# A change to a kernel

A Trainium2 kernel in raw Bass. Each change is traced through the code before it is run; then its result is given, and at the end why.

## The inputs

The reference program's inputs, by name, type and shape:

~~~text
x: float32 [64, 256, 256]
adj: int32 [256, 256]
L0_gnn_mlp1_w: float32 [256, 512]
L0_gnn_mlp1_b: float32 [512]
L0_gnn_mlp2_w: float32 [512, 256]
L0_gnn_mlp2_b: float32 [256]
L0_gnn_W_fc: float32 [512, 512]
L0_gnn_a_fc: float32 [1024, 1]
L0_gnn_W_hand: float32 [256, 256]
L0_gnn_a_hand: float32 [512, 1]
L0_ffn_attention_mask: float32 [8, 1, 1, 4096]
L0_ffn_wr: float32 [256, 1]
L0_ffn_br: float32 [1]
L0_ffn_w1: float32 [256, 1024]
L0_ffn_b1: float32 [1024]
L0_ffn_w2: float32 [1024, 256]
L0_ffn_b2: float32 [256]
L1_gnn_W: float32 [256, 256]
L1_gnn_a: float32 [512, 1]
L1_ffn_W_in: float32 [256, 1160]
L1_ffn_conv_w: float32 [640, 4]
L1_ffn_conv_b: float32 [640]
L1_ffn_dt_bias: float32 [8]
L1_ffn_A_log: float32 [8]
L1_ffn_D: float32 [8]
L1_ffn_norm_w: float32 [512]
L1_ffn_W_out: float32 [512, 256]
L1_ffn_W_lin: float32 [256, 256]
L1_ffn_b_lin: float32 [256]
~~~

## The kernel

This version passes the check below. Parts that the changes do not touch are left out, as marked.

~~~python
from contextlib import ExitStack
import numpy as np
import concourse.bass as bass
from concourse import mybir
ALU = mybir.AluOpType
ACT = mybir.ActivationFunctionType
F32 = mybir.dt.float32
I32 = mybir.dt.int32
AX_X = mybir.AxisListType.X
P = 128
# ... lines 11 to 24 stand in the diff
    root = np.sqrt(nodes)
    return [float(c) for c in np.polynomial.polynomial.polyfit(nodes, np.arctanh(root) / root, degree)]
def gnn_ffn_mamba_kernel(nc, x, adj, mlp1_w, mlp1_b, mlp2_w, mlp2_b, W_fc, a_fc, W_hand, a_hand,
                         wr, br, w1, b1, w2, b2, gW, ga, W_in, conv_w, conv_b, dt_bias, A_log, D_skip,
                         norm_w, W_out, W_lin, b_lin, out):
    B, N, D = x.shape
    H = mlp1_w.shape[1]
    F = w1.shape[1]
    DI = W_out.shape[0]
    NH = D_skip.shape[0]
    HD = DI // NH
    DS = (conv_w.shape[0] - DI) // 2
    TAPS = conv_w.shape[1]
    U = N // P
    KD = D // P
    KH = H // P
    KF = F // P
    KI = DI // P
    KX = KI + 1
    TOPK = max(1, int(0.5 * N)) - 1
    PAD = TAPS - 1
# ... lines 46 to 49 left out
    with ExitStack() as ctx:
        def sb(name, shape, dt=F32):
            return ctx.enter_context(nc.sbuf_tensor(name, shape, dt))
# ... lines 53 to 64 left out
        c_route = sb("c_route", [P, 1])
# ... lines 66 to 75 left out
        n_col = sb("n_col", [P, KI])
        w_comb = sb("w_comb", [P, KI, D])
        c_lin = sb("c_lin", [P, D])
# ... lines 79 to 85 stand in the diff
        epsilon = sb("epsilon", [P, U])
        hold_cols = sb("hold_cols", [P, 4])
# ... lines 88 to 90 left out
        mask0 = sb("mask0", [P, U, N])
# ... lines 92 to 99 left out
        var = {k: sb(f"var_{k}", [P, U]) for k in "aqgm"}
        rstd = {k: sb(f"rstd_{k}", [P, U]) for k in "aqgm"}
# ... lines 102 to 123 stand in the diff
        sc = {k: sb(f"sc_{k}", [P, U, N]) for k in "bg"}
        nmax = {k: sb(f"nmax_{k}", [P, U]) for k in "bg"}
# ... lines 126 to 133 left out
        v1 = ue["b"]
        wrow = sb("wrow", [P, N])
# ... lines 136 to 143 stand in the diff
        selT = sb("selT", [P, KD, P])
        ga_ = sb("ga_", [P, KF, P])
# ... lines 146 to 148 left out
        xs = sb("xs", [P, U, D])
        bc_in = sb("bc_in", [P, PAD + N])
# ... lines 151 to 158 stand in the diff
        dt_w = [sb(f"dt_w{i}", [P, U * NH]) for i in range(14)]
# ... lines 160 to 173 left out
        ysq = th[:, 0:KI, :]
        yss = sb("yss", [P, N])
# ... lines 176 to 180 left out
        A0, A1, A2 = bank("A0"), bank("A1"), bank("A2")
        Q0, Q1 = bank("Q0"), bank("Q1")
        M0, M1, M2 = bank("M0"), bank("M1"), bank("M2")
        def two(b):
            return b[:, :].rearrange("p (u n) -> p u n", u=2)
        def rows1(half, u, extra=0):
            return (A0, A1)[u][:, 0:D + extra] if half == 0 else A2[:, u * D:(u + 1) * D]
# ... lines 188 to 205 stand in the diff
        cum_stored = sem("cum_stored")
# ... lines 207 to 209 left out
        setup_sem = [sem(f"setup{i}") for i in range(5)]
# ... lines 211 to 218 stand in the diff
        w_lin_s = xdt[:, :, 0:D]
        a_log_s = dt_a[:, 0:NH]
        with nc.Block() as setup:
            loads = []
# ... lines 223 to 236 left out
            for at, start, width in ((Z0, 0, DI), (DT0, DI + XBC, NH), (X0, DI, XBC)):
                loads.append((w_in[:, :, at:at + width],
                              W_in[:, start:start + width].rearrange("(k p) n -> p k n", p=P)))
# ... lines 240 to 246 stand in the diff
            loads.append((a_gat_b[:, 0, :], ga.rearrange("n o -> o n").partition_broadcast(P)
                          .rearrange("q o n -> q (o n)")))
            loads.append((w_route[:], row(wr.rearrange("n o -> (n o)"))))
# ... lines 250 to 270 left out
            def _(pool):
# ... lines 272 to 278 stand in the diff
                nc.gpsimd.memset(twos[:], 2.0)
# ... lines 280 to 285 stand in the diff
                                        pattern=[[-1, P]], channel_multiplier=1)
                nc.gpsimd.affine_select(out=causal[:, 0:N], in_=causal[:, 0:N], compare_op=ALU.is_ge, fill=0.0,
# ... lines 288 to 294 stand in the diff
                nc.gpsimd.memset(slot[:, TOPK:], -1.0).then_inc(PL, 1)
            @setup.vector
            def _(v):
                n = [0]
                def done(ins):
                    n[0] += 1
                    ins.then_inc(DV, 1)
                def settle():
                    v.wait_ge(DV, n[0])
                v.wait_ge(LD, 16 * len(loads))
# ... lines 305 to 321 left out
                for half in range(2):
                    for t in range(KH):
                        attend(w_fc[:, t, :, 0:D], w_fc[:, t, 0, D + half:D + half + 1],
                               a_fc_b[:, half, :].rearrange("p (a n) -> p a n", n=D), p1[:])
                    for w, a_b in ((w_hand, a_hand_b), (w_gat, a_gat_b)):
                        for t in range(KD):
# ... lines 328 to 334 stand in the diff
                    done(nc.vector.tensor_scalar(a_row[:, u, :], dt_e[:, 0:NH], -1.0, None, ALU.mult))
                for m in range(KD):
# ... lines 337 to 339 left out
                v.wait_ge(PEs, KD + 1)
                for t in range(KI):
                    done(nc.vector.tensor_scalar(w_comb[:, t, :], (M0, M1)[t // 2][:, (t % 2) * D:(t % 2 + 1) * D],
# ... lines 343 to 349 stand in the diff
                nc.scalar.activation(dt_e[:, 0:NH], a_log_s, ACT.Exp).then_inc(AC, 1)
            @setup.tensor
            def _(pe):
                pe.wait_ge(LD, 16 * len(loads))
# ... lines 354 to 359 left out
                pe.wait_ge(DV, DV_TURNED)
# ... lines 361 to 382 left out
        def parts(name, step, count):
            return {f"{name}.{i}": lambda b, i=i: step(b, i) for i in range(count)}
        def nth(b, per, i):
            return b * per - (per - i)
        def before(eng, semaphore, b):
            if not (isinstance(b, int) and b < 2):
                eng.wait_ge(semaphore, b - 1)
# ... lines 390 to 463 left out
                nc.gpsimd.tensor_scalar(dt8[:], dt[:], 0.125, None, ALU.mult).then_inc(S["da_ready"], 1)
# ... lines 465 to 472 left out
                nc.gpsimd.tensor_tensor(rms[:], ms[:], power[:], ALU.pow).then_inc(S["rms_ready"], 1)
# ... lines 474 to 479 left out
        def _(act):
            def evac_T(k, src):
                def step(b):
                    act.wait_ge(S[f"{k}_xT_ps"], b)
                    nc.scalar.copy(xT[k][:], two(src)).then_inc(S[f"{k}_xT"], 1)
                return step
            def a_mlp1(b):
                for ps, i, m0 in ((A1, 1, 0), (A2, 2, 2)):
                    act.wait_ge(S["o1_ps"], nth(b, 2, i))
                    for m in (m0, m0 + 1):
                        last = nc.scalar.activation(o1T[:, m, :], ps[:, (m - m0) * N:(m - m0 + 1) * N], ACT.Relu,
                                                    bias=c_mlp1[:, m:m + 1])
                last.then_inc(S["o1_ready"], 1)
# ... lines 493 to 499 stand in the diff
                nc.scalar.activation(bcol[:], gcol[:], ACT.Exp)
# ... lines 501 to 524 stand in the diff
                    last = nc.scalar.activation(o2T[:, m, :], A1[:, m * N:(m + 1) * N], ACT.Relu,
                                                bias=c_mlp2[:, m:m + 1])
                last.then_inc(S["o2_ready"], 1)
# ... lines 528 to 547 left out
            def elu_exp(k, ps):
                def step(b):
                    act.wait_ge(S[f"{k}_y_ps"], b)
                    act.wait_ge(S[f"{k}_rr"], b)
                    for u in range(U):
                        last = nc.scalar.activation(ea[k][:, u, :], two(ps)[:, u, :], ACT.Exp, bias=-1.0,
                                                    scale=rr[k][:, u:u + 1])
                    last.then_inc(S[f"{k}_ea"], 1)
                return step
            def b_elu_b(b):
                act.wait_ge(S["b_ea"], b)
                nc.scalar.activation(eb["b"][:], ea["b"][:], ACT.Relu, bias=1.0, scale=-1.0).then_inc(S["b_eb"], 1)
                act.wait_ge(S["b_eb"], b)
                nc.scalar.activation(ec[:], eb["b"][:], ACT.Exp, scale=-1.0).then_inc(S["b_ec"], 1)
            def g_elu(b):
                act.wait_ge(S["g_y_ps"], b)
                act.wait_ge(S["g_rr"], b)
                for u in range(U):
                    last = nc.scalar.activation(ue["g"][:, u, :], two(Q1)[:, u, :], ACT.Copy,
                                                scale=rr["g"][:, u:u + 1])
# ... lines 568 to 573 stand in the diff
                act.wait_ge(S["sel_ps"], b)
                nc.scalar.copy(pickT[:], Q0[:, 0:N])
                nc.scalar.copy(selT[:], Q0[:, N:].rearrange("p (k r) -> p k r", k=KD)).then_inc(S["sel_ready"], 1)
            def q_gelu_a(b):
                act.wait_ge(S["ga_ready"], b)
                nc.scalar.activation(gsq[:], ga_[:], ACT.Square).then_inc(S["gsq_ready"], 1)
            def q_gelu_c(b):
                act.wait_ge(S["gq_ready"], b)
                nc.scalar.activation(gt[:], gq[:], ACT.Tanh, scale=GELU_SCALE * GELU_CUBE).then_inc(S["gt_ready"], 1)
            def first_tap(k, src):
                return nc.scalar.activation(acc[:, k, :], src, ACT.Identity, bias=c_conv[:, k:k + 1],
                                            scale=w_conv[:, k, PAD:PAD + 1])
            def m_xbc_a(b):
                before(act, S["xc_ready"], b)
                act.wait_ge(S["xbc_ps"], nth(b, 3, 1))
# ... lines 589 to 619 left out
            def m_decay(b, i):
                act.wait_ge(S["cumcol_ready"], b)
                act.wait_ge(cum_spread, 16 * b)
                if not (isinstance(b, int) and b < 2):
                    act.wait_ge(S["y_ps"], nth(b, 2, 0))
                dec, columns = ((dec0, cumB), (dec1, cumB[:, :, P:]))[i]
                for h in range(NH):
                    last = nc.scalar.activation(dec[:, h, :], columns[:, h, :], ACT.Relu, bias=cumcol[:, i, h:h + 1],
                                                scale=-1.0)
                last.then_inc(S["fall_ready"], 1)
                act.wait_ge(S["fall_ready"], nth(b, 2, i + 1))
                nc.scalar.activation(dec[:], dec[:], ACT.Exp, scale=-1.0)                    .then_inc(S[("dec0_ready", "dec1_ready")[i]], 1)
            def m_gated(b):
                act.wait_ge(S["yg_ready"], nth(b, 2, 2))
# ... lines 634 to 640 stand in the diff
                q_route=q_route, q_gather=q_gather, q_gelu_a=q_gelu_a, q_gelu_c=q_gelu_c,
                m_xbc_a=m_xbc_a, m_xbc_b=m_xbc_b, m_dt_exp=m_dt_exp, m_silu=m_silu, m_z=m_z,
                **parts("m_decay", m_decay, 2), m_xrow=m_xrow, m_gated=m_gated))
        @block.vector
        def _(v):
            def stats(k, src, ready):
                def step(b):
# ... lines 648 to 651 left out
                    v.wait_ge(S[f"{k}_stats"], nth(b, 2, 1))
# ... lines 653 to 657 left out
            def norm(k, src):
                def step(b):
                    v.wait_ge(S[f"{k}_rstd"], nth(b, 2, 2))
                    for u in range(U):
                        last = nc.vector.tensor_scalar(xn[k][:, u, :], src[:, u, :], mv[k][:, u, 0:1],
                                                       rstd[k][:, u:u + 1], ALU.subtract, ALU.mult)
                    last.then_inc(S[f"{k}_xn"], 1)
# ... lines 665 to 671 stand in the diff
                    last = nc.vector.tensor_copy(f1[:, u, :], (A0, A1)[u][:, D:D + 2])
                last.then_inc(S["f1_ready"], 1)
            def a_maxima(b):
                v.wait_ge(S["fb_ps"], b)
                nc.vector.tensor_reduce(top[:], A2[:, N:2 * N], AX_X, ALU.max).then_inc(S["top_ready"], 1)
                v.wait_ge(S["top_ready"], b)
                nc.vector.tensor_scalar(arg[:], A2[:, 0:N], top[:, 0:1], 1.0 - ALPHA, ALU.add, ALU.mult)\
# ... lines 679 to 684 stand in the diff
                    .then_inc(S["args_ready"], 1)
            def a_probs(b):
                v.wait_ge(S["low_ready"], b)
                for u in range(U):
# ... lines 689 to 715 stand in the diff
                    for u in range(U):
                        last = nc.vector.tensor_copy(fc[k][:, u, :], banks[u][:, D:D + 2])
                    last.then_inc(S[f"{k}_fc"], 1)
                return step
            def mask(k, ps, m):
                def step(b):
                    v.wait_ge(S[f"{k}_fb_ps"], b)
                    for u in range(U):
                        last = nc.vector.scalar_tensor_tensor(out=sc[k][:, u, :], in0=m[:, u, :],
                                                              scalar=fc[k][:, u, 0:1], in1=ps[:, N:2 * N],
                                                              op0=ALU.add, op1=ALU.add)
                    last.then_inc(S[f"{k}_sc"], 1)
                return step
# ... lines 729 to 759 left out
            def b_x1(b):
                v.wait_ge(S["b_ue"], b)
                v.wait_ge(S["res_ps"], b)
                nc.vector.scalar_tensor_tensor(out=v1[:, :, :].rearrange("p u d -> p (u d)"), in0=A1[:, :], scalar=-1.0,
                                               in1=ue["b"][:, :, :].rearrange("p u d -> p (u d)"), op0=ALU.add,
                                               op1=ALU.add).then_inc(S["v1_ready"], 1)
# ... lines 766 to 768 left out
                nc.vector.scalar_tensor_tensor(out=x1[:], in0=v1[:], scalar=0.0, in1=x0[:], op0=ALU.max, op1=ALU.add)\
                    .then_inc(S["x1_ready"], 1)
            def g_x3(b):
                v.wait_ge(S["g_ue"], b)
                before(v, S["x3b_ready"], b)
                nc.vector.scalar_tensor_tensor(out=x3[:], in0=ue["g"][:], scalar=-1.0, in1=x2[:], op0=ALU.add,
                                               op1=ALU.add).then_inc(S["x3_ready"], 1)
            def q_route(b):
                v.wait_ge(S["q_xn"], b)
                for u in range(U):
                    last = nc.vector.scalar_tensor_tensor(out=(junk, wrow)[u][:], in0=xn["q"][:, u, :], scalar=1.0,
# ... lines 780 to 805 stand in the diff
                last.then_inc(S["pick_ready"], 1)
            def q_gelu_a(b):
                for i, ps, k in ((1, Q0, 0), (2, Q1, KF // 2)):
                    v.wait_ge(S["up_ps"], nth(b, 2, i))
# ... lines 810 to 812 left out
            def q_gelu_b(b):
# ... lines 814 to 816 left out
            def q_ffn2(b):
# ... lines 818 to 830 left out
            def m_conv_b(b, i):
# ... lines 832 to 835 left out
                for part, tiles in ((1, ((4, None),)), (2, ((0, M2[:, 0:N]), (1, M2[:, N:]))),
                                    (3, ((2, M0[:, 0:N]), (3, M0[:, N:])))):
                    if i == 0:
                        v.wait_ge(S["acc_ready"], nth(b, 3, part))
# ... lines 840 to 845 left out
            def m_silu(b):
                v.wait_ge(S["th_ready"], b)
# ... lines 848 to 856 stand in the diff
                before(v, S["dec1_ready"], b)
                nc.vector.tensor_tensor_scan(cumT[0:NH, :], ones[0:NH, :], M1[0:NH, 0:N], 0.0, ALU.mult, ALU.add)\
                    .then_inc(S["cumT_ready"], 1)
            def m_cum_col(b):
# ... lines 861 to 863 left out
            def m_cb(b):
                v.wait_ge(S["cb_ps"], b)
                nc.vector.tensor_tensor(cb[:], M1[:, 0:N + P], causal[:], ALU.mult).then_inc(S["cb_ready"], 1)
            def m_dt(b):
# ... lines 868 to 882 left out
            def m_y(b, i):
                v.wait_ge(S["y_ps"], nth(b, 2, i + 1))
# ... lines 885 to 888 left out
                last.then_inc(S["ysum"], 1)
                v.wait_ge(S["ysum"], nth(b, 2, i + 1))
                half = yg[:, 2 * i:2 * i + 2, :]
# ... lines 892 to 899 stand in the diff
                    .then_inc(S["ms_ready"], 1)
            def m_out(b):
                v.wait_ge(S["out_ps"], b)
                v.wait_ge(S["rms_ready"], b)
                v.wait_ge(S["x3b_ready"], b)
# ... lines 905 to 907 left out
                last.then_inc(S["x4_ready"], 1)
            turns(nc.vector, "vector", dict(
# ... lines 910 to 921 stand in the diff
                m_cum_col=m_cum_col, m_cb=m_cb, m_gate=m_gate,
                **parts("m_mix", m_mix, 2), **parts("m_y", m_y, 2), m_dt=m_dt, m_sq=m_sq, m_ms=m_ms, m_out=m_out))
        @block.tensor
        def _(pe):
            def spread_column(row, column):
                return nc.tensor.transpose(row, column.to_broadcast([P, P]), ident[:])
# ... lines 928 to 948 left out
            def a_fc(b, i):
                pe.wait_ge(S["o1_ready"], b)
                half = 1 - i
# ... lines 952 to 957 left out
            def a_bcast(b):
                pe.wait_ge(S["f1_ready"], b)
                pe.wait_ge(S["h1_b"], b)
                for half in range(2):
# ... lines 962 to 986 stand in the diff
                                                z1T[:, k, :], start=(k == 0), stop=(k == KH - 1))
                last.then_inc(S["o2_ps"], 1)
# ... lines 989 to 1123 left out
            def m_y(b, i):
# ... lines 1125 to 1135 left out
                last.then_inc(S["y_ps"], 1)
            def m_ss(b):
                pe.wait_ge(S["yss_ready"], b)
                for u in range(U):
                    last = nc.tensor.matmul(M1[:, u:u + 1], yss[:, u * P:(u + 1) * P], ones[:, 0:1], start=True, stop=True)
                last.then_inc(S["ss_ps"], 1)
            def m_out(b):
                pe.wait_ge(S["yg_ready"], nth(b, 2, 2))
                for u in range(U):
                    for c in range(KI):
                        last = nc.tensor.matmul(M2[:, u * D:(u + 1) * D], yg[:, c, u * P:(u + 1) * P], w_comb[:, c, :],
                                                start=(c == 0), stop=(c == KI - 1))
                last.then_inc(S["out_ps"], 1)
# ... lines 1149 to 1155 stand in the diff
                g_att=att("g", Q1), q_route=q_route, q_gather=q_gather, **parts("q_ffn1", q_ffn1, 2),
                q_ffn2=q_ffn2, q_scatter=q_scatter, m_xbc_a=m_xbc_a, m_xbc_b=m_xbc_b, m_z=m_z, m_da=m_da,
                m_cum_col=m_cum_col, m_cb=m_cb, m_xrow=m_xrow, **parts("m_y", m_y, 2), m_dt=m_dt, m_ss=m_ss, m_out=m_out))
# ... lines 1159 to 1162 left out
def kernel(**inputs):
# ... lines 1164 to 1169 left out
    for name in _INS:
        a = _np.ascontiguousarray(inputs[name])
        arrays[f"in_{name}"] = a
        args.append(nc.dram_tensor(f"in_{name}", a.shape, _mybir.dt.from_np(a.dtype), kind="ExternalInput").ap())
    args.append(nc.dram_tensor("out_0", inputs["x"].shape, F32, kind="ExternalOutput").ap())
# ... lines 1175 to 1177 left out
~~~

## The check

Each version is built for the chip and then run in the instruction-level simulator with its race detector on. The run must end, and the outputs must be finite and agree with the reference within bounds. A version can fail by a data race, a semaphore race, a deadlock, NaN or inf, wrong values, a read of memory that it has not written, or a refusal by the build. The simulator fills memory that was never written with NaN and refuses most reads of bytes that still belong to an earlier tile.

## Change 1, to the kernel above

~~~diff
--- before.py
+++ after.py
@@ -11,14 +11,15 @@
 EPS = 1e-5
 ALPHA = 0.2
 NEG = 9.0e15
+LEAST = 2.0 ** -126
 GELU_CUBE = 0.044715
 GELU_SCALE = 0.7978845608028654
 STEPS = {
-    "tensor": [('a_fc.0', 1), ('a_fc.1', 1), ('q_gather', 2), ('a_bcast', 1), ('g_pturn', 3), ('q_ffn1.0', 2), ('m_cb', 4), ('m_xrow', 4), ('g_att', 3), ('a_att.0', 1), ('a_att.1', 1), ('m_y.0', 4), ('m_y.1', 4), ('a_uturn', 1), ('q_ffn1.1', 2), ('a_mlp2', 1), ('m_out', 4), ('b_proj', 1), ('m_turn', 3), ('m_ss', 4), ('b_bcast', 1), ('m_dt', 3), ('m_z', 3), ('q_ffn2', 2), ('b_pturn', 1), ('b_res', 1), ('q_scatter', 2), ('b_att', 1), ('m_xbc_a', 3), ('m_xbc_b', 3), ('m_da', 3), ('g_turn', 2), ('a_turn', 0), ('m_cum_col', 3), ('g_proj', 2), ('a_mlp1.0', 0), ('g_bcast', 2), ('a_mlp1.1', 0), ('q_route', 1)],
-    "scalar": [('m_xbc_a', 3), ('g_turn', 2), ('a_turn', 0), ('m_xbc_b', 3), ('g_proj', 2), ('a_mlp1', 0), ('q_route', 1), ('m_decay.0', 3), ('m_silu', 3), ('g_exp', 2), ('q_gather', 1), ('a_fcol', 0), ('g_pturn', 2), ('a_factors', 0), ('m_xrow', 3), ('m_decay.1', 3), ('a_att', 0), ('a_elu_b', 0), ('g_elu', 2), ('g_att', 2), ('a_mlp2', 0), ('q_gelu_a', 1), ('m_gated', 3), ('m_turn', 2), ('b_proj', 0), ('q_gelu_c', 1), ('m_z', 2), ('m_dt_exp', 2), ('b_exp', 0), ('b_pturn', 0), ('b_att', 0), ('b_elu_b', 0)],
-    "vector": [('a_probs', 1), ('m_mix.0', 4), ('a_att', 1), ('m_mix.1', 4), ('a_elu_c', 1), ('g_elu_b', 3), ('a_uturn', 1), ('m_y.0', 4), ('m_y.1', 4), ('g_x3', 3), ('m_stats', 3), ('q_gelu_a', 2), ('m_norm', 3), ('b_proj', 1), ('q_gelu_b', 2), ('m_sq', 4), ('m_ms', 4), ('m_out', 4), ('b_mask', 1), ('q_ffn2', 2), ('b_lrelu', 1), ('b_max', 1), ('a_stats', 0), ('m_dt', 3), ('m_gate', 3), ('q_scatter', 2), ('b_pturn', 1), ('q_x2', 2), ('g_stats', 2), ('g_norm', 2), ('b_elu_c', 1), ('b_x1', 1), ('a_norm', 0), ('m_scan', 3), ('q_stats', 1), ('m_conv_b.0', 3), ('g_proj', 2), ('q_norm', 1), ('m_cum_col', 3), ('q_route', 1), ('g_mask', 2), ('m_conv_b.1', 3), ('q_route_col', 1), ('m_conv_b.2', 3), ('g_lrelu', 2), ('q_rank', 1), ('g_max', 2), ('a_fc', 0), ('a_fcol', 0), ('m_silu', 3), ('a_maxima', 0), ('g_pturn', 2), ('m_cb', 3)],
-    "gpsimd": [('a_norm', 0), ('m_da', 3), ('q_norm', 1), ('m_xrow', 3), ('q_turn', 1), ('m_turn', 3), ('m_norm', 2), ('m_rms', 3), ('m_dt_log', 2), ('g_norm', 1)],
-    "sync": [('a_load', 0), ('m_spread', 3), ('a_residual', 0), ('m_store', 3)],
+    "tensor": [('q_gather', 3), ('b_att', 2), ('m_cum_col', 5), ('q_ffn1.0', 3), ('b_res', 2), ('q_ffn1.1', 3), ('a_mlp1.0', 1), ('a_mlp1.1', 1), ('m_xrow', 5), ('m_cb', 5), ('a_fc.0', 1), ('a_fc.1', 1), ('q_ffn2', 3), ('a_bcast', 1), ('a_spread', 1), ('m_turn', 4), ('q_scatter', 3), ('m_y.0', 5), ('m_y.1', 5), ('a_att.0', 1), ('g_turn', 3), ('a_att.1', 1), ('g_proj', 3), ('m_out', 5), ('g_bcast', 3), ('m_ss', 5), ('m_dt', 4), ('q_route', 2), ('a_mlp2', 1), ('m_z', 4), ('g_pturn', 3), ('b_proj', 1), ('m_xbc_a', 4), ('b_bcast', 1), ('m_xbc_b', 4), ('m_da', 4), ('a_turn', 0), ('g_att', 3), ('b_pturn', 1)],
+    "vector": [('g_stats', 4), ('a_probs', 2), ('g_norm', 4), ('m_y.0', 6), ('m_y.1', 6), ('q_norm', 3), ('g_proj', 4), ('m_sq', 6), ('q_route', 3), ('a_elu_c', 2), ('g_mask', 4), ('m_ms', 6), ('g_lrelu', 4), ('m_dt', 5), ('a_norm', 1), ('g_max', 4), ('m_out', 6), ('q_rank', 3), ('m_gate', 5), ('b_proj', 2), ('b_mask', 2), ('b_lrelu', 2), ('b_max', 2), ('g_pturn', 4), ('m_scan', 5), ('m_conv_b.0', 5), ('b_pturn', 2), ('m_conv_b.1', 5), ('g_elu_b', 4), ('m_conv_b.2', 5), ('m_cum_col', 5), ('b_elu_c', 2), ('b_x1', 2), ('q_gelu_a', 3), ('m_silu', 5), ('g_x3', 4), ('q_stats', 2), ('a_stats', 0), ('q_gelu_b', 3), ('m_stats', 4), ('m_cb', 5), ('a_fc', 1), ('m_norm', 4), ('q_ffn2', 3), ('m_mix.0', 5), ('a_fcol', 1), ('m_mix.1', 5), ('q_scatter', 3), ('a_maxima', 1), ('a_sums', 1), ('a_spread', 1), ('q_x2', 3)],
+    "scalar": [('a_att', 1), ('m_gated', 5), ('a_elu_b', 1), ('g_proj', 3), ('q_route', 2), ('m_dt_exp', 4), ('g_exp', 3), ('a_mlp2', 1), ('m_z', 4), ('b_proj', 1), ('g_pturn', 3), ('m_xbc_a', 4), ('m_xbc_b', 4), ('b_exp', 1), ('g_att', 3), ('b_pturn', 1), ('g_elu', 3), ('q_gather', 2), ('b_att', 1), ('b_elu_b', 1), ('a_turn', 0), ('m_silu', 4), ('q_gelu_a', 2), ('a_mlp1', 0), ('m_decay.0', 4), ('q_gelu_c', 2), ('m_decay.1', 4), ('m_xrow', 4), ('a_factors', 0), ('a_sums', 0), ('a_low', 0), ('a_fcol', 0), ('g_turn', 2), ('m_turn', 3)],
+    "gpsimd": [('a_norm', 0), ('q_norm', 2), ('g_norm', 3), ('q_turn', 2), ('m_rms', 5), ('m_dt_log', 4), ('m_da', 4), ('m_turn', 4), ('m_norm', 3), ('m_xrow', 4)],
+    "sync": [('a_load', 0), ('a_residual', 2), ('m_store', 6), ('m_spread', 5)],
 }
 def log1p_coefficients(degree):
     nodes = (1 + np.cos(np.pi * (np.arange(64) + 0.5) / 64)) / 18
@@ -79,7 +80,7 @@
         ident = sb("ident", [P, P])
         ones = sb("ones", [P, N])
         causal = sb("causal", [P, N + P])
-        earlier = sb("earlier", [P, U, N])
+        tie_gap = sb("tie_gap", [P, U, N])
         slot_i = sb("slot_i", [P, P], I32)
         slot = sb("slot", [P, P])
         power = sb("power", [P, U])
@@ -102,22 +103,26 @@
         xn = {k: sb(f"xn_{k}", [P, U, D]) for k in "aqgm"}
         xT = {k: sb(f"xT_{k}", [P, KD, N]) for k in "agm"}
         o1T = sb("o1T", [P, KH, N])
-        h1 = sb("h1", [P, U, H // D, D + 2])
+        h1 = sb("h1", [P, U, H // D, D])
         f1 = sb("f1", [P, U, 2])
         top = sb("top", [P, 1])
         arg = sb("arg", [P, N])
         fac = sb("fac", [P, 2, N])
         args = fac
         gcol = sb("gcol", [P, U])
+        tcol = sb("tcol", [P, U])
+        tops = sb("tops", [P, 2])
+        falls = sb("falls", [P, 2])
+        ends = sb("ends", [P, 2, U])
+        brow = sb("brow", [P, 2, N])
         bcol = sb("bcol", [P, U])
         dcol = sb("dcol", [P, U])
         low = sb("low", [P, U, N])
         p1 = low
         r1 = sb("r1", [P, U])
-        e1 = sb("e1", [P, U, H])
-        e1m = e1x = e1
-        u1 = sb("u1", [P, U, H])
-        z1T = e1[:, :, :].rearrange("p u (h n) -> p (u h) n", n=N)
+        rs1 = sb("rs1", [P, U])
+        e1 = sb("e1", [P, KH, N])
+        e1m = e1x = u1 = z1T = e1
         o2T = sb("o2T", [P, KD, N])
         hp = {k: sb(f"hp_{k}", [P, U, D]) for k in "bg"}
         fc = {k: sb(f"fc_{k}", [P, U, 2]) for k in "bg"}
@@ -136,8 +141,6 @@
         wsum = sb("wsum", [P, U])
         wcol = sb("wcol", [P, U])
         junk = sb("junk", [P, N])
-        above = sb("above", [P, U])
-        ties = sb("ties", [P, U])
         rank = sb("rank", [P, U])
         pick = sb("pick", [P, U, P])
         pickT = sb("pickT", [P, N])
@@ -151,8 +154,8 @@
         acc = sb("acc", [P, KX, N])
         th = sb("th", [P, KX, N])
         xc = acc
-        bT = sb("bT", [DS, N])
-        cT = sb("cT", [DS, N])
+        bT = sb("bT", [P, N])
+        cT = sb("cT", [P, N])
         dt_a = sb("dt_a", [P, U * NH])
         dt_e = sb("dt_e", [P, U * NH])
         dt_p = sb("dt_p", [P, U * NH])
@@ -188,18 +191,18 @@
         NAMES = """a_stats a_rstd a_xn a_xT_ps a_xT  q_stats q_rstd q_xn
             g_stats g_rstd g_xn g_xT_ps g_xT  m_stats m_rstd m_xn m_xT_ps m_xT
             o1_ps o1_ready h1_ps h1_a h1_b f1_ready fb_ps top_ready gcol_ready
-            arg_ready args_ready fac_ready bd_ready low_ready p1_ready y1_ps r1_ready e1_ready e1m_ready
-            e1x_ready u1_ready u1T_ps z1_ready o2_ps o2_ready x1_ready
+            arg_ready args_ready fac_ready bd_ready low_ready tops_ready tcol_ready ends_ready ends_exp brow_ready part_ready sum_ready r1_ready rb_ps norm_ready p1_ready
+            y1_ps e1_ready e1m_ready e1x_ready u1_ready z1_ready o2_ps o2_ready x1_ready
             b_h_ps b_hp b_fc b_fb_ps b_sc b_lr b_nmax b_pr b_pT_ps b_pT b_rr b_y_ps b_ea b_eb b_ec b_ue
             res_ps v1_ready
             g_h_ps g_hp g_fc g_fb_ps g_sc g_lr g_nmax g_pr g_pT_ps g_pT g_rr g_y_ps g_ea g_eb g_ue
-            wsum_ready w_ps wrow_ready wcol_ready counts_ready rank_ready pick_ready sel_ps sel_ready
+            wsum_ready w_ps wrow_ready rank_ready pick_ready sel_ps sel_ready
             up_ps ga_ready gsq_ready gq_ready gt_ready gl_ready yff_ps yff_ready sc_ps xs_ready
             x2_ready x3_ready
             xbc_ps acc_ready conv th_ready xc_ready
             dt_ps dt_a_ready dt_abs dt_e_ready dt_chain dt_ready dA_ps cumT_ready cumc_ps cumcol_ready
             cb_ps cb_ready z_ps tz_ready gz_ready xr_ps xr_ready xdt_ready fall_ready dec0_ready dec1_ready mix_ready
-            y_ps ysum yg_ready sq_ready yss_ready ss_ps ms_ready da_ready rms_ready out_ps x3b_ready x4_ready"""
+            y_ps ysum yg_ready sq_ready sq_half yss_ready ss_ps ms_ready da_ready rms_ready out_ps x3b_ready x4_ready"""
         S = {name: sem(name) for name in NAMES.split()}
         x_loaded = sem("x_loaded")
         x0_loaded = sem("x0_loaded")
@@ -211,8 +214,8 @@
         DV, PL, PEs, AC, LD = setup_sem
         adj_i = acc[:, 0:2, :]
         adj_f = th[:, 0:2, :]
-        a_fc_b = e1
-        a_hand_b = u1
+        a_fc_b = e1[:, :, :].rearrange("p (s h) n -> p s (h n)", s=2)
+        a_hand_b = th[:, 2:4, :].rearrange("p (s h) n -> p s (h n)", s=1)
         a_gat_b = xr
         w_out_s = dec0[:, 0:KI, 0:D]
         w_outT = dec0[:, KI:KI + KD + 2, 0:D]
@@ -240,7 +243,7 @@
             loads.append((w_out_s, W_out.rearrange("(k p) n -> p k n", p=P)))
             loads.append((w_lin_s, W_lin.rearrange("(k p) n -> p k n", p=P)))
             loads.append((w_conv[:], conv_w.rearrange("(k p) t -> p k t", p=P)))
-            loads.append((a_fc_b[:], a_fc.rearrange("(s n) o -> (n o) s", s=1).rearrange("n s -> s n")
+            loads.append((a_fc_b, a_fc.rearrange("(s n) o -> (n o) s", s=1).rearrange("n s -> s n")
                           .partition_broadcast(P).rearrange("q s (h n) -> q (s h) n", h=2)))
             loads.append((a_hand_b[:, 0, :], a_hand.rearrange("n o -> o n").partition_broadcast(P)
                           .rearrange("q o n -> q (o n)")))
@@ -272,7 +275,7 @@
                 nc.gpsimd.memset(ident[:], 0.0)
                 nc.gpsimd.memset(ones[:], 1.0)
                 nc.gpsimd.memset(causal[:], 1.0)
-                nc.gpsimd.memset(earlier[:], 1.0)
+                nc.gpsimd.memset(tie_gap[:], 0.0)
                 nc.gpsimd.memset(power[:], -0.5)
                 nc.gpsimd.memset(epsilon[:], EPS)
                 nc.gpsimd.memset(inverse[:], -1.0)
@@ -280,6 +283,8 @@
                 for i, c in enumerate(LOG):
                     nc.gpsimd.memset(log_c[:, i, :], 2.0 * c)
                 nc.gpsimd.memset(cumT[:], 0.0)
+                nc.gpsimd.memset(bT[:], 0.0)
+                nc.gpsimd.memset(cT[:], 0.0)
                 nc.gpsimd.iota(slot_i[:], pattern=[[1, P]], base=0, channel_multiplier=0).then_inc(PL, 1)
                 pool.wait_ge(PL, 1)
                 nc.gpsimd.affine_select(out=ident[:], in_=ident[:], compare_op=ALU.not_equal, fill=1.0, base=0,
@@ -288,7 +293,7 @@
                                         base=0, pattern=[[1, N]], channel_multiplier=-1)
                 nc.gpsimd.affine_select(out=causal[:, N:], in_=causal[:, N:], compare_op=ALU.is_ge, fill=0.0,
                                         base=0, pattern=[[1, P]], channel_multiplier=-1)
-                nc.gpsimd.affine_select(out=earlier[:], in_=earlier[:], compare_op=ALU.is_gt, fill=0.0, base=0,
+                nc.gpsimd.affine_select(out=tie_gap[:], in_=tie_gap[:], compare_op=ALU.is_gt, fill=LEAST, base=0,
                                         pattern=[[P, U], [-1, N]], channel_multiplier=1)
                 nc.gpsimd.tensor_copy(slot[:], slot_i[:]).then_inc(PL, 1)
                 pool.wait_ge(PL, 2)
@@ -328,7 +333,8 @@
                             attend(w[:, t, 0:D], w[:, t, D + half:D + half + 1],
                                    a_b[:, 0, half * D:(half + 1) * D], p1[:, 0, :])
                 done(nc.vector.tensor_scalar(d_col[:], d_col[:], 0.5, None, ALU.mult))
-                done(nc.vector.memset(h1[:, :, 0, D:D + 1], 1.0))
+                done(nc.vector.memset(tops[:, 0:1], -1.0))
+                done(nc.vector.memset(tops[:, 1:2], -ALPHA))
                 done(nc.vector.tensor_scalar(w_down[:], w_down[:], 0.5, None, ALU.mult))
                 v.wait_ge(AC, 1)
                 for u in range(U):
@@ -343,7 +349,7 @@
                                                  n_col[:, t:t + 1], None, ALU.mult))
                 settle()
                 nc.vector.memset(bc_in[:, 0:PAD], 0.0).then_inc(consts, 1)
-            DV_TURNED = 2 + 3 + U + 2 * (KH + KD + KD) + 2 + 1 + U + KD
+            DV_TURNED = 2 + 3 + U + 2 * (KH + KD + KD) + 3 + 1 + U + KD
             @setup.scalar
             def _(act):
                 act.wait_ge(LD, 16 * len(loads))
@@ -493,7 +499,7 @@
             def a_fcol(b):
                 act.wait_ge(S["f1_ready"], b)
                 for u in range(U):
-                    last = nc.scalar.activation(h1[:, u, 0, 0:D], (A0, A1)[u][:, 0:D], ACT.Identity, bias=1.0)
+                    last = nc.scalar.activation(h1[:, u, 0, :], (A0, A1)[u][:, 0:D], ACT.Identity, bias=1.0)
                 last.then_inc(S["h1_a"], 1)
             def a_factors(b):
                 act.wait_ge(S["gcol_ready"], b)
@@ -501,24 +507,37 @@
                 nc.scalar.activation(dcol[:], gcol[:], ACT.Exp, scale=ALPHA).then_inc(S["bd_ready"], 1)
                 act.wait_ge(S["args_ready"], b)
                 nc.scalar.activation(fac[:], args[:], ACT.Exp).then_inc(S["fac_ready"], 1)
-                act.wait_ge(S["fac_ready"], b)
+            def a_sums(b):
+                act.wait_ge(S["tops_ready"], b)
+                for i, rate in enumerate((1.0, ALPHA)):
+                    last = nc.scalar.activation(brow[:, i, :], A2[:, N:2 * N], ACT.Exp, bias=falls[:, i:i + 1], scale=rate)
+                last.then_inc(S["brow_ready"], 1)
+                act.wait_ge(S["ends_ready"], b)
+                nc.scalar.activation(ends[:], ends[:], ACT.Exp).then_inc(S["ends_exp"], 1)
+                act.wait_ge(S["ends_exp"], b)
+                act.wait_ge(S["brow_ready"], b)
+                for u in range(U):
+                    last = nc.scalar.activation(low[:, u, :], brow[:, 1, :], ACT.Copy, scale=ends[:, 1, u:u + 1])
+                last.then_inc(S["part_ready"], 1)
+            def a_low(b):
+                act.wait_ge(S["norm_ready"], b)
                 act.wait_ge(S["bd_ready"], b)
                 for u in range(U):
                     last = nc.scalar.activation(low[:, u, :], fac[:, 1, :], ACT.Copy, scale=dcol[:, u:u + 1])
                 last.then_inc(S["low_ready"], 1)
             def a_att(b):
-                act.wait_ge(S["r1_ready"], b)
-                for half in range(H // D):
-                    act.wait_ge(S["y1_ps"], nth(b, 2, half + 1))
-                    for u in range(U):
-                        last = nc.scalar.activation(e1[:, u, half * D:(half + 1) * D], rows1(half, u), ACT.Exp,
-                                                    bias=-1.0, scale=r1[:, u:u + 1])
-                last.then_inc(S["e1_ready"], 1)
+                for i, ps in enumerate((A0, A2)):
+                    act.wait_ge(S["y1_ps"], nth(b, 2, i + 1))
+                    nc.scalar.activation(e1[:, 2 * i:2 * i + 2, :], two(ps), ACT.Exp, bias=-1.0).then_inc(S["e1_ready"], 1)
             def a_elu_b(b):
-                act.wait_ge(S["e1_ready"], b)
-                nc.scalar.activation(e1m[:], e1[:], ACT.Relu, bias=1.0, scale=-1.0).then_inc(S["e1m_ready"], 1)
-                act.wait_ge(S["e1m_ready"], b)
-                nc.scalar.activation(e1x[:], e1m[:], ACT.Exp, scale=-1.0).then_inc(S["e1x_ready"], 1)
+                for i in range(2):
+                    half = e1[:, 2 * i:2 * i + 2, :]
+                    act.wait_ge(S["e1_ready"], nth(b, 2, i + 1))
+                    nc.scalar.activation(half, half, ACT.Relu, bias=1.0, scale=-1.0).then_inc(S["e1m_ready"], 1)
+                for i in range(2):
+                    half = e1[:, 2 * i:2 * i + 2, :]
+                    act.wait_ge(S["e1m_ready"], nth(b, 2, i + 1))
+                    nc.scalar.activation(half, half, ACT.Exp, scale=-1.0).then_inc(S["e1x_ready"], 1)
             def a_mlp2(b):
                 act.wait_ge(S["o2_ps"], b)
                 for m in range(KD):
@@ -568,6 +587,8 @@
                 last.then_inc(S["g_eb"], 1)
             def q_route(b):
                 act.wait_ge(S["w_ps"], b)
+                before(act, S["x2_ready"], b)
+                nc.scalar.activation(wcol[:], wsum[:], ACT.Identity, bias=c_route[:, 0:1])
                 nc.scalar.activation(wrow[:], Q0[:, 0:N], ACT.Identity, bias=c_route[:, 0:1])\
                     .then_inc(S["wrow_ready"], 1)
             def q_gather(b):
@@ -634,7 +655,7 @@
                 nc.scalar.activation(ysq, yg, ACT.Square).then_inc(S["sq_ready"], 1)
             turns(nc.scalar, "scalar", dict(
                 a_turn=evac_T("a", A0), g_turn=evac_T("g", Q0), m_turn=evac_T("m", M0),
-                a_mlp1=a_mlp1, a_fcol=a_fcol, a_factors=a_factors, a_att=a_att, a_elu_b=a_elu_b, a_mlp2=a_mlp2,
+                a_mlp1=a_mlp1, a_fcol=a_fcol, a_factors=a_factors, a_sums=a_sums, a_low=a_low, a_att=a_att, a_elu_b=a_elu_b, a_mlp2=a_mlp2,
                 b_proj=proj("b", (A0, A2)), g_proj=proj("g", (Q0, Q1)),
                 b_exp=softmax("b"), g_exp=softmax("g"), b_pturn=pturn("b", A2), g_pturn=pturn("g", Q1),
                 b_att=elu_exp("b", A2), g_att=elu_exp("g", Q1), b_elu_b=b_elu_b, g_elu=g_elu,
@@ -665,7 +686,7 @@
                 return step
             def a_fc(b):
                 v.wait_ge(S["h1_ps"], nth(b, 2, 1))
-                nc.vector.tensor_scalar(h1[:, :, 1, 0:D], two(A2), 1.0, None, ALU.add).then_inc(S["h1_b"], 1)
+                nc.vector.tensor_scalar(h1[:, :, 1, :], two(A2), 1.0, None, ALU.add).then_inc(S["h1_b"], 1)
             def a_fcol(b):
                 v.wait_ge(S["h1_ps"], nth(b, 2, 2))
                 for u in range(U):
@@ -679,6 +700,13 @@
                     .then_inc(S["arg_ready"], 1)
                 nc.vector.tensor_scalar(gcol[:], f1[:, :, 1], top[:, 0:1], None, ALU.subtract)\
                     .then_inc(S["gcol_ready"], 1)
+                nc.vector.tensor_scalar(falls[:], tops[:], top[:, 0:1], None, ALU.mult).then_inc(S["tops_ready"], 1)
+                nc.vector.tensor_scalar(tcol[:], f1[:, :, 0], top[:, 0:1], 1.0 - ALPHA, ALU.add, ALU.mult)\
+                    .then_inc(S["tcol_ready"], 1)
+                v.wait_ge(S["tcol_ready"], b)
+                nc.vector.tensor_scalar(ends[:, 0, :], tcol[:], 0.0, None, ALU.min)
+                nc.vector.tensor_scalar(ends[:, 1, :], tcol[:], 0.0, -1.0, ALU.max, ALU.mult)\
+                    .then_inc(S["ends_ready"], 1)
                 v.wait_ge(S["arg_ready"], b)
                 nc.vector.tensor_scalar(args[:, 0, :], arg[:], 0.0, None, ALU.min)
                 nc.vector.tensor_scalar(args[:, 1, :], arg[:], 0.0, -1.0, ALU.max, ALU.mult)\
@@ -689,27 +717,30 @@
                     last = nc.vector.scalar_tensor_tensor(out=p1[:, u, :], in0=fac[:, 0, :], scalar=bcol[:, u:u + 1],
                                                           in1=low[:, u, :], op0=ALU.mult, op1=ALU.max)
                 last.then_inc(S["p1_ready"], 1)
-            def a_att(b):
-                v.wait_ge(S["y1_ps"], nth(b, 2, 1))
-                for u in range(U):
-                    last = nc.vector.reciprocal(r1[:, u:u + 1], (A0, A1)[u][:, D:D + 1])
-                last.then_inc(S["r1_ready"], 1)
+            def a_sums(b):
+                v.wait_ge(S["part_ready"], b)
+                for u in range(U):
+                    last = nc.vector.scalar_tensor_tensor(out=low[:, u, :], in0=brow[:, 0, :], scalar=ends[:, 0, u:u + 1],
+                                                          in1=low[:, u, :], op0=ALU.mult, op1=ALU.max,
+                                                          accum_out=rs1[:, u:u + 1])
+                last.then_inc(S["sum_ready"], 1)
+                v.wait_ge(S["sum_ready"], b)
+                nc.vector.reciprocal(r1[:], rs1[:]).then_inc(S["r1_ready"], 1)
+            def a_spread(b):
+                v.wait_ge(S["rb_ps"], b)
+                v.wait_ge(S["fac_ready"], b)
+                nc.vector.tensor_tensor(fac[:], fac[:], A1[:, None, 0:N].to_broadcast([P, 2, N]), ALU.mult)\
+                    .then_inc(S["norm_ready"], 1)
             def a_elu_c(b):
-                v.wait_ge(S["e1x_ready"], b)
-                for u in range(U):
-                    for half in range(H // D):
-                        cols = slice(half * D, (half + 1) * D)
-                        last = nc.vector.scalar_tensor_tensor(out=u1[:, u, cols], in0=rows1(half, u),
-                                                              scalar=r1[:, u:u + 1], in1=e1x[:, u, cols],
-                                                              op0=ALU.mult, op1=ALU.max)
-                last.then_inc(S["u1_ready"], 1)
-            def a_uturn(b):
-                for i, ps, c in ((1, A2, 0), (2, A0, 2)):
-                    v.wait_ge(S["u1T_ps"], nth(b, 2, i))
-                    last = nc.vector.scalar_tensor_tensor(out=z1T[:, c:c + 2, :].rearrange("p c n -> p (c n)"), in0=ps[:, :],
-                                                   scalar=-1.0, in1=o1T[:, c:c + 2, :].rearrange("p c n -> p (c n)"),
-                                                          op0=ALU.add, op1=ALU.add)
-                last.then_inc(S["z1_ready"], 1)
+                for i, ps in enumerate((A0, A2)):
+                    v.wait_ge(S["e1x_ready"], nth(b, 2, i + 1))
+                    half = e1[:, 2 * i:2 * i + 2, :]
+                    nc.vector.tensor_tensor(half, two(ps), half, ALU.max).then_inc(S["u1_ready"], 1)
+                for i in range(2):
+                    v.wait_ge(S["u1_ready"], nth(b, 2, i + 1))
+                    half = e1[:, 2 * i:2 * i + 2, :]
+                    nc.vector.scalar_tensor_tensor(out=half, in0=half, scalar=-1.0, in1=o1T[:, 2 * i:2 * i + 2, :],
+                                                   op0=ALU.add, op1=ALU.add).then_inc(S["z1_ready"], 1)
             def fcol(k, banks):
                 def step(b):
                     v.wait_ge(S[f"{k}_h_ps"], b)
@@ -780,26 +811,14 @@
                                                           in1=w_route[:], op0=ALU.mult, op1=ALU.mult,
                                                           accum_out=wsum[:, u:u + 1])
                 last.then_inc(S["wsum_ready"], 1)
-            def q_route_col(b):
+            def q_rank(b):
                 v.wait_ge(S["wrow_ready"], b)
-                for u in range(U):
-                    last = nc.vector.scalar_tensor_tensor(out=junk[:, u * P:(u + 1) * P], in0=wrow[:, u * P:(u + 1) * P],
-                                                          scalar=1.0, in1=ident[:], op0=ALU.mult, op1=ALU.mult,
-                                                          accum_out=wcol[:, u:u + 1])
-                last.then_inc(S["wcol_ready"], 1)
-            def q_rank(b):
-                v.wait_ge(S["wcol_ready"], b)
                 spare = gsq[:, :, :].rearrange("p (a c) r -> p a (c r)", a=4)
                 for u in range(U):
-                    nc.vector.tensor_scalar(spare[:, 2 * u, :], wrow[:], wcol[:, u:u + 1], None,
-                                            ALU.is_gt, ALU.add, accum_out=above[:, u:u + 1])
-                    last = nc.vector.scalar_tensor_tensor(out=spare[:, 2 * u + 1, :], in0=wrow[:],
-                                                          scalar=wcol[:, u:u + 1], in1=earlier[:, u, :],
-                                                          op0=ALU.is_equal, op1=ALU.mult,
-                                                          accum_out=ties[:, u:u + 1])
-                last.then_inc(S["counts_ready"], 1)
-                v.wait_ge(S["counts_ready"], b)
-                nc.vector.tensor_tensor(rank[:], above[:], ties[:], ALU.add).then_inc(S["rank_ready"], 1)
+                    last = nc.vector.scalar_tensor_tensor(out=spare[:, u, :], in0=wrow[:], scalar=wcol[:, u:u + 1],
+                                                          in1=tie_gap[:, u, :], op0=ALU.subtract, op1=ALU.is_ge,
+                                                          accum_out=rank[:, u:u + 1])
+                last.then_inc(S["rank_ready"], 1)
                 v.wait_ge(S["rank_ready"], b)
                 for u in range(U):
                     last = nc.vector.tensor_scalar(pick[:, u, :], slot[:], rank[:, u:u + 1], None, ALU.is_equal)
@@ -848,9 +867,9 @@
                 c = acc
                 nc.vector.scalar_tensor_tensor(out=xc[:, 0:KI, :], in0=th[:, 0:KI, :], scalar=1.0, in1=c[:, 0:KI, :],
                                                op0=ALU.add, op1=ALU.mult)
-                nc.vector.scalar_tensor_tensor(out=bT[:], in0=th[0:DS, KI, :], scalar=1.0, in1=c[0:DS, KI, :],
+                nc.vector.scalar_tensor_tensor(out=bT[0:DS, :], in0=th[0:DS, KI, :], scalar=1.0, in1=c[0:DS, KI, :],
                                                op0=ALU.add, op1=ALU.mult)
-                nc.vector.scalar_tensor_tensor(out=cT[:], in0=th[DS:, KI, :], scalar=1.0, in1=c[DS:, KI, :],
+                nc.vector.scalar_tensor_tensor(out=cT[0:DS, :], in0=th[DS:, KI, :], scalar=1.0, in1=c[DS:, KI, :],
                                                op0=ALU.add, op1=ALU.mult).then_inc(S["xc_ready"], 1)
             def m_scan(b):
                 v.wait_ge(S["dA_ps"], b)
@@ -892,8 +911,9 @@
                 nc.vector.tensor_tensor(half, half, gz[:, 2 * i:2 * i + 2, :], ALU.mult).then_inc(S["yg_ready"], 1)
             def m_sq(b):
                 v.wait_ge(S["sq_ready"], b)
-                nc.vector.tensor_reduce(yss[:], ysq.rearrange("p k n -> p n k"), AX_X, ALU.add)\
-                    .then_inc(S["yss_ready"], 1)
+                nc.vector.tensor_tensor(ysq[:, 0:2, :], ysq[:, 0:2, :], ysq[:, 2:4, :], ALU.add).then_inc(S["sq_half"], 1)
+                v.wait_ge(S["sq_half"], b)
+                nc.vector.tensor_tensor(yss[:], ysq[:, 0, :], ysq[:, 1, :], ALU.add).then_inc(S["yss_ready"], 1)
             def m_ms(b):
                 v.wait_ge(S["ss_ps"], b)
                 nc.vector.tensor_scalar(ms[:], M1[:, 0:U], 1.0 / DI, 4.0 * EPS, ALU.mult, ALU.add)\
@@ -910,12 +930,12 @@
                 a_stats=stats("a", x_in, None), q_stats=stats("q", x1, "x1_ready"),
                 g_stats=stats("g", x2, "x2_ready"), m_stats=stats("m", x3, "x3_ready"),
                 a_norm=norm("a", x_in), q_norm=norm("q", x1), g_norm=norm("g", x2), m_norm=norm("m", x3),
-                a_fc=a_fc, a_fcol=a_fcol, a_maxima=a_maxima, a_probs=a_probs, a_att=a_att, a_elu_c=a_elu_c,
-                a_uturn=a_uturn, b_proj=fcol("b", (A0, A2)), g_proj=fcol("g", (Q0, Q1)), b_mask=mask("b", A0, mask0),
+                a_fc=a_fc, a_fcol=a_fcol, a_maxima=a_maxima, a_probs=a_probs, a_sums=a_sums, a_spread=a_spread, a_elu_c=a_elu_c,
+                b_proj=fcol("b", (A0, A2)), g_proj=fcol("g", (Q0, Q1)), b_mask=mask("b", A0, mask0),
                 g_mask=mask("g", Q0, mask1), b_lrelu=lrelu("b"), g_lrelu=lrelu("g"),
                 b_max=rowmax("b"), g_max=rowmax("g"), b_pturn=rowsum("b"),
                 g_pturn=rowsum("g"), b_elu_c=elu_max("b", A2, ec, "b_ec"), g_elu_b=g_elu_b,
-                b_x1=b_x1, g_x3=g_x3, q_route=q_route, q_route_col=q_route_col, q_rank=q_rank,
+                b_x1=b_x1, g_x3=g_x3, q_route=q_route, q_rank=q_rank,
                 q_gelu_a=q_gelu_a, q_gelu_b=q_gelu_b,
                 q_ffn2=q_ffn2, q_scatter=q_scatter, q_x2=q_x2, **parts("m_conv_b", m_conv_b, PAD), m_silu=m_silu,
                 m_scan=m_scan,
@@ -962,25 +982,22 @@
                     for u in range(U):
                         last = spread_column(A2[:, half * N + u * P:half * N + (u + 1) * P], f1[:, u, half:half + 1])
                 last.then_inc(S["fb_ps"], 1)
+            def a_spread(b):
+                pe.wait_ge(S["r1_ready"], b)
+                pe.wait_ge(S["h1_a"], b)
+                for u in range(U):
+                    last = spread_column(A1[:, u * P:(u + 1) * P], r1[:, u:u + 1])
+                last.then_inc(S["rb_ps"], 1)
             def a_att(b, half):
                 pe.wait_ge(S["p1_ready"], b)
                 pe.wait_ge(S[("h1_a", "h1_b")[half]], b)
-                for u in range(U):
+                for c in range(2):
                     for j in range(U):
-                        last = nc.tensor.matmul(rows1(half, u, 1), p1[:, j, u * P:(u + 1) * P],
-                                                h1[:, j, half, 0:D + 1 - half],
-                                                start=(j == 0), stop=(j == U - 1))
+                        last = nc.tensor.matmul((A0, A2)[half][:, c * N:(c + 1) * N], h1[:, j, half, c * P:(c + 1) * P],
+                                                p1[:, j, :], start=(j == 0), stop=(j == U - 1))
                 last.then_inc(S["y1_ps"], 1)
-            def a_uturn(b):
-                pe.wait_ge(S["u1_ready"], b)
-                for ps, c0 in ((A2, 0), (A0, 2)):
-                    for c in (c0, c0 + 1):
-                        for u in range(U):
-                            last = nc.tensor.transpose(ps[:, (c - c0) * N + u * P:(c - c0) * N + (u + 1) * P],
-                                                       u1[:, u, c * P:(c + 1) * P], ident[:])
-                    last.then_inc(S["u1T_ps"], 1)
             def a_mlp2(b):
-                pe.wait_ge(S["z1_ready"], b)
+                pe.wait_ge(S["z1_ready"], nth(b, 2, 2))
                 for m in range(KD):
                     for k in range(KH):
                         last = nc.tensor.matmul(A1[:, m * N:(m + 1) * N], w_mlp2[:, k, m * P:(m + 1) * P],
@@ -1149,7 +1166,7 @@
             turns(nc.tensor, "tensor", dict(
                 a_turn=turn_rows("a", A0, "b_sc"), g_turn=turn_rows("g", Q0),
                 m_turn=turn_rows("m", M0, "xr_ready"), **parts("a_mlp1", a_mlp1, 2), **parts("a_fc", a_fc, 2),
-                a_bcast=a_bcast, **parts("a_att", a_att, H // D), a_uturn=a_uturn,
+                a_bcast=a_bcast, **parts("a_att", a_att, H // D), a_spread=a_spread,
                 a_mlp2=a_mlp2, b_proj=proj("b", "o2_ready", o2T, w_hand, (A0, A2)),
                 g_proj=proj("g", "g_xT", xT["g"], w_gat, (Q0, Q1)), b_res=b_res, b_bcast=bcast("b", A0),
                 g_bcast=bcast("g", Q0), b_pturn=pturn("b", A2), g_pturn=pturn("g", Q1), b_att=att("b", A2),
~~~

### Trace

1. Hunks in order.
   - `STEPS`: new order and shifts on every engine. Adds `a_spread`, `a_sums`, `a_low`; drops `a_uturn`, `q_route_col`, and vector `a_att`.
   - `earlier` becomes `tie_gap`. `h1` loses its ones column. New `tcol`, `tops`, `falls`, `ends`, `brow`, `rs1`. `e1` now also serves as `u1` and `z1T`.
   - `above` and `ties` go. `bT` and `cT` grow to P rows.
   - Semaphore names change. `a_fc_b` and `a_hand_b` move to `e1` and `th[:, 2:4]`.
   - Setup: loads, memsets, `affine_select`, two `tops` memsets, `DV_TURNED`.
   - Scalar: `a_fcol`, `a_factors`, `a_sums`, `a_low`, `a_att`, `a_elu_b`, `q_route`.
   - Vector: `a_fc`, `a_maxima`, `a_sums`, `a_spread`, `a_elu_c`, `q_rank`, `m_silu`, `m_sq`.
   - Tensor: `a_spread` on A1, `a_att` into A0/A2, `a_mlp2`.

2. Setup counts. One `done(...)` memset on `h1` is replaced by two on `tops`, and the constant term goes from 2 to 3, so `DV_TURNED` still matches. `a_fc_b` is `e1` seen as 2 by (2·256) = 2 by 512. `a_hand_b` is two 256-wide planes of `th`, 512 wide, disjoint from `adj_f = th[:, 0:2, :]`. `bT` and `cT` are zeroed whole on GpSimd before the main block, so rows DS to 127 read as zero in a full-height matmul. These close.

3. Rank. The select keeps 0 where p + 128u − n > 0 and fills `LEAST` elsewhere. An earlier n therefore counts on wrow − wcol ≥ 0, and the row itself or a later n only on a strictly positive gap. The diagonal gives 0 ≥ 2^-126, false. Is `wcol` bitwise the same value as `wrow`? Both are `Identity` with `c_route` on the same sums, one of them moved by the tensor engine. The write of `wcol` has no increment of its own, but `wrow_ready` hangs on the next ScalarE instruction, and the Trainium skill's PSUM page calls that queue strict FIFO. Closed.

4. Softmax arithmetic. With s the first column of `f1`, t the second and T = `top`: `falls` = (−T, −0.2T), so `brow` = exp(t−T) and exp(0.2(t−T)). `ends` = exp(min(0.8(s+T), 0)) and exp(−max(0.8(s+T), 0)). The max of the products, summed over the free axis, is the row sum in the partition layout of `r1`. Spreading `r1` across columns and multiplying both planes of `fac` normalises `p1` per output column. `h1` holds h + 1, so the transposed product is y + 1, matching `bias=-1.0` and the later −1. The values are consistent.

5. Buffer `low`. Scalar `a_sums` writes it, vector `a_sums` rewrites it in place, and scalar `a_low` overwrites it after `norm_ready`. Vector reaches `norm_ready` only after `sum_ready`, `r1_ready` and `rb_ps`, so the order between these uses holds. Against the previous item, scalar `('a_att', 1)` waits for both `y1_ps` increments of b−1 before `a_sums` of b in the same turn. No hazard there.

6. Bank A2. The vector's last A2 read in `a_maxima` is `arg`, and `tops_ready` is incremented by a later vector instruction, so the scalar read of `A2[:, N:2 * N]` begins after it. Bank A1: tensor `a_spread` overwrites `A1[:, 0:N]`, which scalar `a_fcol` reads as `(A0, A1)[u][:, 0:D]`. The guard is `pe.wait_ge(S["h1_a"], b)`, so the data is protected. The question is when `h1_a` can arrive.

7. Who increments `h1_a`? Only scalar `a_fcol`, by `last.then_inc(S["h1_a"], 1)`. Its place in the new scalar list is `('a_factors', 0), ('a_sums', 0), ('a_low', 0), ('a_fcol', 0)`. All four have shift 0, so they treat the same b in the same turn, with `a_fcol` last. In the old list `a_fcol` preceded `a_factors`.

8. First item, b = 1, engine by engine.
   - Scalar: `a_factors` needs `gcol_ready` and `args_ready`. These follow from vector `a_maxima`, which needs `fb_ps`. Tensor `a_bcast` waits on `f1_ready` and `h1_b`, both from the vector engine, so it runs without `a_fcol`. Scalar `a_sums` needs `tops_ready` and `ends_ready` and passes, raising `part_ready` to 1.
   - Scalar next enters `a_low`: `act.wait_ge(S["norm_ready"], b)`, with `norm_ready` at 0.
   - Vector: `a_sums` raises `sum_ready` and `r1_ready` to 1. Then `a_spread` stops at `v.wait_ge(S["rb_ps"], b)`, with `rb_ps` at 0.
   - Tensor: `a_spread` passes `r1_ready` ≥ 1 and stops at `pe.wait_ge(S["h1_a"], b)`, with `h1_a` at 0. `rb_ps` is incremented only after this step.
   - `h1_a` is raised only after scalar leaves `a_low`.

9. Can an escape exist? Later items give no stray increment, since each semaphore in the ring has one producer and b = 1 blocks all three engines. The tensor list puts `('a_spread', 1)` right after `('a_bcast', 1)`, and the vector list puts `('a_spread', 1)` right after `('a_sums', 1)`; shifts only choose the turn and do not split the scalar order. The body of `turns` is left out. Its inputs are these ordered lists, and each engine executes its waits in that order. The cycle is `a_low` → `norm_ready` → `rb_ps` → `h1_a` → `a_fcol`, which sits behind `a_low`.

10. Remaining places, briefly. In-place `e1` halves are chained by `e1_ready`, `e1m_ready`, `e1x_ready`, `u1_ready` and `z1_ready`, each counted 2 per item, and tensor waits `nth(b, 2, 2)`. `m_sq` halves its sum behind `sq_half`. `a_turn` into A0 is guarded by `b_sc`, with `b_bcast` ahead of it in the tensor list. None of these shows a fault.

11. Weighing. The arithmetic and buffer reuse hold, but the three-engine ring closes on the first item under every timing, before any output of that item is formed. The forecast is a run that stops with scalar in `a_low`, vector in `a_spread` and tensor in `a_spread`.

Verdict before the run: it deadlocks (chance of passing: 4 in 100).

### Result

The version deadlocked.

~~~text
DeadlockException: Deadlock detected!
simulate(): machine quiescent with 20 timeline(s) still parked — deadlock:
  core 0 I-1892: parked on SemWait { wait: SyncWait { sync_type: semaphore, id: 140, ant_name: Some("rb_ps"), wait_mode: sem_ge_imm, wait_value: Some(1), wait_reg: None }, receive_overhead_ns: 11 }
  core 0 I-229: parked on SemWait { wait: SyncWait { sync_type: semaphore, id: 102, ant_name: Some("a_xn"), wait_mode: sem_ge_imm, wait_value: Some(2), wait_reg: None }, receive_overhead_ns: 0 }
  core 0 I-347: parked on SemWait { wait: SyncWait { sync_type: semaphore, id: 100, ant_name: Some("a_stats"), wait_mode: sem_ge_imm, wait_value: Some(6), wait_reg: None }, receive_overhead_ns: 35 }
  core 0 I-3580: parked on SemWait { wait: SyncWait { sync_type: semaphore, id: 121, ant_name: Some("h1_a"), wait_mode: sem_ge_imm, wait_value: Some(1), wait_reg: None }, receive_overhead_ns: 29 }
[cut]
~~~

## Trying a fix

Steps 7 to 9 already found this fault: I-1892 is parked on `rb_ps` at 1, as vector `a_spread` would be, and I-3580 on `h1_a` at 1, as tensor `a_spread` would be. The list is cut before any `norm_ready` wait. The repair restores `a_fcol` ahead of `a_factors`.

~~~diff
--- before.py
+++ after.py
@@ -18,5 +18,5 @@
     "tensor": [('q_gather', 3), ('b_att', 2), ('m_cum_col', 5), ('q_ffn1.0', 3), ('b_res', 2), ('q_ffn1.1', 3), ('a_mlp1.0', 1), ('a_mlp1.1', 1), ('m_xrow', 5), ('m_cb', 5), ('a_fc.0', 1), ('a_fc.1', 1), ('q_ffn2', 3), ('a_bcast', 1), ('a_spread', 1), ('m_turn', 4), ('q_scatter', 3), ('m_y.0', 5), ('m_y.1', 5), ('a_att.0', 1), ('g_turn', 3), ('a_att.1', 1), ('g_proj', 3), ('m_out', 5), ('g_bcast', 3), ('m_ss', 5), ('m_dt', 4), ('q_route', 2), ('a_mlp2', 1), ('m_z', 4), ('g_pturn', 3), ('b_proj', 1), ('m_xbc_a', 4), ('b_bcast', 1), ('m_xbc_b', 4), ('m_da', 4), ('a_turn', 0), ('g_att', 3), ('b_pturn', 1)],
     "vector": [('g_stats', 4), ('a_probs', 2), ('g_norm', 4), ('m_y.0', 6), ('m_y.1', 6), ('q_norm', 3), ('g_proj', 4), ('m_sq', 6), ('q_route', 3), ('a_elu_c', 2), ('g_mask', 4), ('m_ms', 6), ('g_lrelu', 4), ('m_dt', 5), ('a_norm', 1), ('g_max', 4), ('m_out', 6), ('q_rank', 3), ('m_gate', 5), ('b_proj', 2), ('b_mask', 2), ('b_lrelu', 2), ('b_max', 2), ('g_pturn', 4), ('m_scan', 5), ('m_conv_b.0', 5), ('b_pturn', 2), ('m_conv_b.1', 5), ('g_elu_b', 4), ('m_conv_b.2', 5), ('m_cum_col', 5), ('b_elu_c', 2), ('b_x1', 2), ('q_gelu_a', 3), ('m_silu', 5), ('g_x3', 4), ('q_stats', 2), ('a_stats', 0), ('q_gelu_b', 3), ('m_stats', 4), ('m_cb', 5), ('a_fc', 1), ('m_norm', 4), ('q_ffn2', 3), ('m_mix.0', 5), ('a_fcol', 1), ('m_mix.1', 5), ('q_scatter', 3), ('a_maxima', 1), ('a_sums', 1), ('a_spread', 1), ('q_x2', 3)],
-    "scalar": [('a_att', 1), ('m_gated', 5), ('a_elu_b', 1), ('g_proj', 3), ('q_route', 2), ('m_dt_exp', 4), ('g_exp', 3), ('a_mlp2', 1), ('m_z', 4), ('b_proj', 1), ('g_pturn', 3), ('m_xbc_a', 4), ('m_xbc_b', 4), ('b_exp', 1), ('g_att', 3), ('b_pturn', 1), ('g_elu', 3), ('q_gather', 2), ('b_att', 1), ('b_elu_b', 1), ('a_turn', 0), ('m_silu', 4), ('q_gelu_a', 2), ('a_mlp1', 0), ('m_decay.0', 4), ('q_gelu_c', 2), ('m_decay.1', 4), ('m_xrow', 4), ('a_factors', 0), ('a_sums', 0), ('a_low', 0), ('a_fcol', 0), ('g_turn', 2), ('m_turn', 3)],
+    "scalar": [('a_att', 1), ('m_gated', 5), ('a_elu_b', 1), ('g_proj', 3), ('q_route', 2), ('m_dt_exp', 4), ('g_exp', 3), ('a_mlp2', 1), ('m_z', 4), ('b_proj', 1), ('g_pturn', 3), ('m_xbc_a', 4), ('m_xbc_b', 4), ('b_exp', 1), ('g_att', 3), ('b_pturn', 1), ('g_elu', 3), ('q_gather', 2), ('b_att', 1), ('b_elu_b', 1), ('a_turn', 0), ('m_silu', 4), ('q_gelu_a', 2), ('a_mlp1', 0), ('m_decay.0', 4), ('q_gelu_c', 2), ('m_decay.1', 4), ('m_xrow', 4), ('a_fcol', 0), ('a_factors', 0), ('a_sums', 0), ('a_low', 0), ('g_turn', 2), ('m_turn', 3)],
     "gpsimd": [('a_norm', 0), ('q_norm', 2), ('g_norm', 3), ('q_turn', 2), ('m_rms', 5), ('m_dt_log', 4), ('m_da', 4), ('m_turn', 4), ('m_norm', 3), ('m_xrow', 4)],
     "sync": [('a_load', 0), ('a_residual', 2), ('m_store', 6), ('m_spread', 5)],
~~~

Scalar `a_fcol` needs only `f1_ready`, which vector raises before the `gcol_ready` that `a_factors` awaits, so the move adds no cycle. It raises `h1_a` before `a_low`, which frees both `a_spread` steps. The earlier write of `h1` still follows scalar `a_att`, whose `y1_ps` waits cover the previous item's matmuls. No count or space changes. The remaining risk is a race or ordering fault elsewhere in the new lists that the deadlock hid. Chance of passing: 87 in 100.

The patched version passed the check.

The run confirms that the move removes the deadlock and that the new step lists pass the check in the simulator; the patched version was not run on a chip. The patch cures the fault and drops no line of the change's arithmetic or buffers. It gives up only the new place of `a_fcol`. A place between `a_sums` and `a_low` would also break the cycle by the code, but no run tested it.

## Why change 1 failed

An engine stops at an unmet wait and does not reach the later steps of its list until that wait is met, so the only step that raises a semaphore to a count must not stand behind a wait that depends on that same count. This rests on the code's ordered lists. The kernel before the change had `a_fcol` ahead of `a_factors` and no `rb_ps` wait. The Trainium skill's page on debugging hangs names an unsatisfiable set of semaphore waits as a cause of hangs, so a chip would hang too (not run).

The trace in hindsight. Steps 7 to 9 decided it, and they hold: the single producer of `h1_a`, its place behind `a_low`, and the ring through `rb_ps` and `norm_ready` at b = 1. Step 1 is wrong in two details: it says that `e1` "now also serves as" `z1T`, but `z1T` was already a view of `e1` before the change, and only `u1` is newly placed there; and it says that `a_fc_b` moves to `e1`, but `a_fc_b` was `e1` before the change too and only gets a new view of it, while `a_hand_b` does move. Step 2 rests on a guess in "in a full-height matmul", since the tensor lines that use `bT` and `cT` are left out. Step 9 rests on the left-out body of `turns`, and the deadlock bears its reading out. The failing run stops at the ring on the first item and so does not complete a test of the closures of steps 3 to 6 and 10; the patched version, which leaves all of those lines as they were, passed, and that supports them in the simulator only.

To carry over. When a change adds a wait whose supply crosses to other engines and back, or reorders the step lists, follow each such wait to its only producer for the first item and check that the producer does not come later for that item, by turn (shift) and then by place in the list, on an engine already waiting in that chain.
